# A change to a kernel

A Trainium2 kernel in raw Bass. Each change is traced through the code before it is run; then its result is given, and at the end why.

## The inputs

From the reference program:

~~~python
kernel_name = 'mk_flamingo_gated_d1_seqx_r8_d10e80'
~~~

The reference program's inputs, by name, type and shape:

~~~text
x: float32 [32, 64, 512]
ctx_4096: float32 [32, 64, 512]
g_xattn: float32 [1]
g_ffn: float32 [1]
L0_xattn_Wq: float32 [512, 4096]
L0_xattn_Wk: float32 [512, 1024]
L0_xattn_Wv: float32 [512, 1024]
L0_xattn_Wo: float32 [4096, 512]
L0_xattn_q_norm_w: float32 [128]
L0_xattn_k_norm_w: float32 [128]
L0_ffn_gate_w: float32 [513, 3]
L0_ffn_gate_b: float32 [3]
L0_ffn_w1: float32 [3, 512, 512]
L0_ffn_b1: float32 [3, 512]
L0_ffn_w2: float32 [3, 512, 512]
L0_ffn_b2: float32 [3, 512]
~~~

## The kernel

This version passes the check below. Parts that the changes do not touch are left out, as marked.

~~~python
import concourse.bass as bass
from concourse import mybir
from contextlib import ExitStack
B, S, D = 32, 64, 512
HEADS, KVH, HD = 32, 8, 128
GRP = HEADS // KVH
NE = 3
P = 128
CH = D // P
NB = P // S
CELLS = 4
QUARTERS = B // (NB * CELLS)
ITS = KVH // 2
NIT = QUARTERS * ITS
GATED = (QUARTERS - 1) * ITS
UNITS = 2 * CELLS
NUNIT = NIT * UNITS
# ... lines 18 to 29 left out
SETS = ((0, (QUARTERS - 1) * CELLS), ((QUARTERS - 1) * CELLS, CELLS))
# ... lines 31 to 33 left out
XBUF = 4
ROW_AT, ROWS = {}, 0
# ... lines 36 to 38 left out
def flamingo_block(nc, x, ctx_rows, g_xattn, g_ffn, wq, wk, wv, wo, qnw, knw, gate_w, gate_b, w1, b1, w2, b2, consts, x2_dram, p_dram, q_dram, out):
# ... lines 40 to 52 left out
    with es:
# ... lines 54 to 66 left out
        gw_sb = gw_all.rearrange("p (d e) -> p d e", e=NE)
# ... lines 68 to 115 left out
        hg = sb("hg", [P, n12, NE])
        hgt = sb("hgt", [P, 2, NE])
        gate_stat = sb("gate_stat", [P, 2, 6]), sb("gate_mom", [P, 5, 2]), sb("gate_mean", [P, 2]), sb("gate_vare", [P, 2]), sb("gate_minus", [P, 2])
        gate_mean, gate_vare = gate_stat[2:4]
        gate_rstd = sb("gate_rstd", [P, 2])
        gate_shift = sb("gate_shift", [P, 2])
        gw_sum = sb("gw_sum", [P, NE])
        gwl = sb("gwl", [P, NE])
        gb = sb("gb", [P, NE])
        slot_t = [sb(f"slot_t{k}", [1, 2 * n], i32) for k, n in enumerate(TILES)]
        pick_t = [sb(f"pick_t{k}", [1, 2 * n], i32) for k, n in enumerate(TILES)]
        def scratch(region, n):
# ... lines 128 to 140 left out
            out = {"rt": [take(n) for _ in range(19)], "r3": [take(n, NE) for _ in range(8)], "pick": take(2, n, NE),
                   "both": take(n, NE), "gate": take(n, NE), "own": take(2, n, NE),
# ... lines 143 to 158 left out
        after = sb("after", [P, 3 * 4 * PIECE])
        b2_sb, gw_late, set_two, junk_a, junk_d = (after[:, a:b] for a, b in (
            (0, NE * D), (NE * D, 2 * NE * D), (2 * NE * D, 3 * NE * D), (9 * D, 10 * D), (10 * D, 11 * D)))
        gw_late_v = gw_late.rearrange("p (d e) -> p d e", e=NE)
        homes = [scratch(y_free, SETS[0][1]), scratch(set_two, SETS[1][1])]
        def bank(name, n=1):
            return es.enter_context(nc.psum_tensor("ps_" + name, [P, n * 512], fp32))
        ps_q, ps_kv, ps_tq, ps_s, ps_tp, ps_o, ps_y = (bank(n, 2 if n == "kv" else 1) for n in ("q", "kv", "tq", "s", "tp", "o", "y"))
# ... lines 167 to 170 left out
        q_bank = [ps_kv1 if s in (5, 7) else ps_q[:, :] for s in range(UNITS)]
# ... lines 172 to 182 left out
        y_next, x2_out = sem("y_next"), sem("x2_out")
        q_done, kv_done, tk_done, s_done, o_done, y_done = (sem(n) for n in (
            "q_done", "kv_done", "k_transposed", "scores_done", "o_done", "y_done"))
        q_sq, q_eps, q_pow, q_set, q_turn, q_out, q_in = (sem(n) for n in (
# ... lines 187 to 191 left out
        pThi_set, pTlo_set, oThi_set, oTlo_set, y_added = (sem(n) for n in ("pT_hi_set", "pT_lo_set", "oT_hi_set", "oT_lo_set", "y_added"))
        g_stats, g_mom, g_eps, g_norm, g_pow, g_copy, g_dot, g_abs, w_sum, g_kept, gw_in, gw_in2, f_bias, b1_in, b2_in, s_rows = (sem(n) for n in (
            "gate_stats", "gate_moments", "gate_eps", "gate_rstd", "gate_shift", "gate_row_copied", "gate_dots", "gate_strength", "gate_w_sum", "gate_kept",
# ... lines 195 to 205 left out
        def wait(eng, s, value):
            if not isinstance(value, int) or value > 0:
                eng.wait_ge(s, value)
        def since(it, s, back):
            return not isinstance(it, int) or it * UNITS + s >= back
        def prep_stage(it, q):
            if q == QUARTERS - 1:
                return -UNITS
# ... lines 214 to 218 left out
        def piece_home(t, it, j):
            last = isinstance(it, int) and it == NIT - 1
# ... lines 221 to 225 left out
            if last:
                first = (kvt_hi if t is w_hi else kvt_lo)
# ... lines 228 to 256 left out
        def kvt_cell(t, par, cell):
            if isinstance(cell, int):
                v = t[:, (par * CELLS + cell) * TILE:(par * CELLS + cell + 1) * TILE]
            else:
                v = t[:, bass.ds(par * CELLS * TILE + cell * TILE, TILE)]
            return v.rearrange("p (c n) -> p c n", c=CH)
        def prep_dst(t, par, cell, src):
            v = kvt_cell(t, par, cell)
            if src == 1:
                return v[:, :, S:3 * S]
            return v.rearrange("p c (r s) -> p c r s", r=4)[:, :, 0:4:3, :]
        def as_fp32(a):
            return a.bitcast(fp32)
        def bank_rows(b, src):
            v = b.rearrange("p (c t) -> p c t", c=CH)
            return v if src == 1 else v.rearrange("p c (b s) -> p c b s", b=NB)
        first_bank = ((ps_y, ps_tp, ps_y, ps_y), (ps_tq, ps_s, ps_o, ps_o))
        def set_of(t):
            return (0, t) if t < TILES[0] else (1, t - TILES[0])
        def kind(n):
            return (n + n // 2) % 2
        def expert_of(eng, n):
            k, t = set_of(n // 2)
            eng.wait_ge(tab_set, k + 1)
            at = kind(n) * TILES[k] + t
            return eng.value_load(pick_t[k][0:1, at:at + 1], min_val=kind(n), max_val=kind(n) + 1)
        def iterations(eng, body):
            body(0, 0)
            with eng.Fori(1, ITS) as it:
                body(it, 0)
            for q in range(1, QUARTERS - 1):
                with eng.Fori(q * ITS, (q + 1) * ITS) as it:
                    body(it, q)
            with eng.Fori(GATED, NIT - 2) as it:
                body(it, QUARTERS - 1)
            body(NIT - 2, QUARTERS - 1)
            body(NIT - 1, QUARTERS - 1)
        def gated(it, q):
            if q in (1, 2):
                return ((it - ITS, it - q * ITS),)
            if q == QUARTERS - 1 and not isinstance(it, int):
# ... lines 298 to 304 stand in the diff
        block = es.enter_context(nc.Block())
        @block.sync
        def _(sp):
            def cols(t, c, n, first):
                return t[:, c, first:first + n] if isinstance(first, int) else t[:, c, bass.ds(first, n)]
            def load_piece(it, j):
                n = FIRST + it * TURNS + j
                gp, coming = ((it + k) % ITS if isinstance(it, int) else sp.snap((it + k) % ITS) for k in range(2))
                if not isinstance(it, int) or n >= FIRST + RING:
                    sp.wait_ge(w_lo_set, n - RING + 1 - FIRST_LO)
                else:
                    sp.wait_ge(first_lo if n % 2 else w_lo_set, n % RING // 2 + 1)
                dst = raw[:, j % RING, :]
                last = isinstance(it, int) and it == NIT - 1
                if j < 4:
                    src = cols(wq_v, j, PIECE, gp * (2 * PIECE) + PIECE)
                elif j < 8:
                    src = out_rows(gp * (2 * GRP) + j - 4)
                elif last and j < 12:
                    src = w1_v[:, j - 8, :]
                elif last and j < 16:
                    src = out_rows(gp * (2 * GRP) + GRP + j - 12)
                elif last:
                    src = w1_v[:, CH + j - 16, :] if j < 20 else w2_v[:, j - 20, :]
                elif j < 16:
                    if j < 12:
                        src = cols(wq_v, j - 8, PIECE, coming * (2 * PIECE))
                    else:
                        src = kv_src(j - 12, coming)
                        dst = dst.rearrange("p (c n) -> p c n", c=2)
                else:
                    src = out_rows(gp * (2 * GRP) + GRP + j - 16)
# ... lines 337 to 343 left out
            def row(t, cell):
                return t[:, cell, :] if isinstance(cell, int) else t[:, bass.ds(sp.snap(cell), 1), :].rearrange("p a d -> p (a d)")
            def load_x(it):
# ... lines 347 to 349 left out
                sp.dma_start(xrow, row(x_rows, p)).then_inc(xrow_in, 16)
            def load_ctx(it):
                p = it + CELLS
                sp.wait_ge(xn_set, p + 1)
                sp.dma_start(xrow, row(c_rows, p)).then_inc(crow_in, 16)
            def load_y(q):
                sp.wait_ge(x2_out, 16 * (q - 1))
                sp.wait_ge(g_kept, 1 + CELLS * (q - 1))
                sp.dma_start(y[:, q % 2 * CELLS:(q % 2 + 1) * CELLS, :], x_rows[:, q * CELLS:(q + 1) * CELLS, :]).then_inc(y_next, 16)
            def store_y(q):
                sp.wait_ge(y_added, (q + 1) * (UNITS * ITS))
# ... lines 361 to 376 left out
            def unit_loads(it, s):
                if since(it, s, 1):
                    turned = it * UNITS + s if isinstance(it, int) else sp.snap(it * UNITS + s)
                    get_q(turned, (s + 1) % 2)
                coming = [(it, j) for j in pieces_of(it, s + 1)] if s < UNITS - 1 else [(it + 1, j) for j in pieces_of(it + 1, 0)]
                if isinstance(it, int) and (it == 0 and s == 0 or it == NIT - 1 and s == UNITS - 1):
                    coming = []
                if since(it, s, 2):
                    turned = it * UNITS + s - 1 if isinstance(it, int) else sp.snap(it * UNITS + (s - 1))
# ... lines 386 to 388 left out
                if since(it, s, 2):
# ... lines 390 to 392 left out
            def iteration_loads(it, ctx=True, x=True, y_of=None):
                for s in range(UNITS):
                    unit_loads(it, s)
                    if y_of is not None and s == 2:
# ... lines 397 to 409 left out
            def store_tile(t):
                k, at = set_of(t)
                half = P // NB
                for b in range(NB):
                    r = sp.value_load(slot_t[k][0:1, NB * at + b:NB * at + b + 1], min_val=0, max_val=B - 1)
                    sp.wait_ge(t_y, 2 * t + 2)
                    wait(sp, t_out, 16 * (NB * t + b))
# ... lines 417 to 428 left out
            for s in range(UNITS):
                unit_loads(0, s)
                if s == 2:
                    load_x(0)
                    sp.dma_start(y[:, CELLS:2 * CELLS, :], x_rows[:, CELLS:2 * CELLS, :]).then_inc(y_next, 16)
# ... lines 434 to 440 left out
            with sp.Fori(1, ITS) as it:
                iteration_loads(it)
            iteration_loads(ITS)
            store_y(0)
            with sp.Fori(ITS + 1, 2 * ITS) as it:
                iteration_loads(it)
            iteration_loads(2 * ITS, y_of=2)
            store_y(1)
            with sp.Fori(2 * ITS + 1, GATED - 1) as it:
# ... lines 450 to 454 left out
            for s in range(UNITS):
                unit_loads(NIT - 2, s)
                if s == 0:
                    sp.wait_ge(g_kept, 1 + n12)
# ... lines 459 to 463 left out
            for s in range(UNITS):
# ... lines 465 to 494 left out
            sp.wait_ge(y_added, NUNIT)
# ... lines 496 to 510 left out
        def _(pool):
# ... lines 512 to 524 left out
            def gate_power(c, n):
                pool.wait_ge(g_eps, c + 1)
                pow_(gate_rstd[:, 0:n], gate_vare[:, 0:n], n).then_inc(g_norm, 1)
                pool.wait_ge(g_norm, c + 1)
                nc.gpsimd.tensor_tensor(gate_shift[:, 0:n], gate_stat[4][:, 0:n], gate_rstd[:, 0:n], ALU.mult).then_inc(g_pow, 1)
            def gate_keep(k, j):
                pool.wait_ge(g_dot, k * NE + NE)
# ... lines 532 to 535 left out
                nc.gpsimd.tensor_copy(hg[:, bass.ds(at, 1), :].rearrange("p a e -> p (a e)"), hgt[:, j, :]).then_inc(g_kept, 1)
            def iteration(it, q):
                for s in range(UNITS):
                    i = it * UNITS + s
# ... lines 540 to 553 left out
                    cells = gated(it, q)
                    if cells and s == stats_unit(q):
                        gate_power(it - ITS, len(cells))
                    for j, (k, _cell) in enumerate(cells):
                        if s == strength_unit(j):
                            gate_keep(k, j)
            nc.gpsimd.memset(hgt[:, :, :], 0.0).then_inc(g_kept, 1)
# ... lines 561 to 576 left out
        def _(act_e):
# ... lines 578 to 584 left out
            def q_part(i, s):
                act_e.wait_ge(q_done, i + 1)
                wait(act_e, q_out, 16 * i)
                for g in range(GRP):
                    last = nc.scalar.activation(q_blocks[:, g * HD:(g + 1) * HD], q_bank[s][:, g * HD:(g + 1) * HD], ACT.Square,
                                                accum_out=ssq[:, 0, g:g + 1])
                last.then_inc(q_sq, 1)
            def p_high(m):
                act_e.wait_ge(p_in, 64 * (m + 1))
                wait(act_e, o_done, m)
# ... lines 595 to 599 left out
            def put_q(i, half):
                act_e.wait_ge(q_turn, i + 1)
                act_e.dma_start(q_dram[half], q_blocks).then_inc(q_out, 16)
            def kv_part(it, c):
                act_e.wait_ge(kv_done, it * CELLS + c + 1)
                for b in range(NB):
                    for hh in range(2):
                        last = nc.scalar.activation(khat[:, b, hh, :], kv_all[:, 0, b, hh, :], ACT.Square,
                                                    accum_out=ssk[:, 0, b * 2 + hh:b * 2 + hh + 1])
                last.then_inc(k_sq, 1)
                nc.scalar.activation(v_hi[:, c, :, :, :], kv_all[:, 1, :, :, :], ACT.Copy, scale=tanh_x).then_inc(vhi_set, 1)
            def softmax(m):
                act_e.wait_ge(max_set, m + 1)
                wait(act_e, p_turn, m)
                for r in range(GRP):
                    last = nc.scalar.activation(prob[:, r, :], ps_s[:, r * HD:(r + 1) * HD], ACT.Exp,
                                                bias=nmax[:, r:r + 1], accum_out=rsum[:, r:r + 1])
                last.then_inc(exp_set, 1)
            def first_turned(cell, src):
                turned, hi_set = ((ctx_t, ctx_hi), (lat_t, lat_hi))[src]
                act_e.wait_ge(turned, cell + 1)
                nc.scalar.activation(prep_dst(kvt_hi, 0, cell, src), bank_rows(first_bank[src][cell][:, :], src), ACT.Copy).then_inc(hi_set, 1)
            def gate_strength(c, k, j, row):
# ... lines 623 to 625 left out
                nc.scalar.activation(xn, row, ACT.Abs, scale=gate_rstd[:, j:j + 1], bias=gate_shift[:, j:j + 1],
                                     accum_out=asum[:, bass.ds(act_e.snap(k), 1)]).then_inc(g_abs, 1)
            def iteration(it, q):
                start = isinstance(it, int) and it == 0
                for s in range(UNITS):
                    i = it * UNITS + s
                    if since(it, s, 2):
                        softmax(i - 2)
                    q_part(i, s)
                    if since(it, s, 3):
# ... lines 636 to 642 left out
                    for j, (k, cell) in enumerate(gated(it, q)):
                        if s == strength_unit(j):
                            at = act_e.snap(cell + (q - 1) % 2 * CELLS)
                            gate_strength(it - ITS, k, j, y[:, bass.ds(at, 1), :].rearrange("p a d -> p (a d)"))
# ... lines 647 to 653 left out
                    if since(it, s, 3):
# ... lines 655 to 662 left out
            def late_strength(c):
                act_e.wait_ge(l_norm, c + 1)
                wait(act_e, l_abs, c)
                nc.scalar.activation(junk_a, h[:, c, :], ACT.Abs, accum_out=asum[:, c:c + 1]).then_inc(l_abs, 1)
            def h_high(t):
                act_e.wait_ge(t_hturn, t + 1)
                wait(act_e, t_up, 2 * t - 2)
                nc.scalar.activation(hT_hi[t % 2], h_bank, ACT.Copy).then_inc(t_hhi, 1)
            def a_high(n):
                act_e.wait_ge(t_turn, n + 1)
                wait(act_e, t_down, n - 1)
                nc.scalar.activation(aT_hi[n % 2], turn_bank[n % 2], ACT.Copy).then_inc(t_ahi, 1)
            def functions(n):
                t, b = n // 2, n % 2
                act_e.wait_ge(t_b1, n + 1)
                wait(act_e, t_turn, n - 1)
# ... lines 679 to 681 left out
                for dst, f, on in (one[::-1], two[::-1], two, one)[n % 4]:
                    last = nc.scalar.activation(dst, t1[b], f, scale=on)
                last.then_inc(t_act, 1)
            act_e.dma_start(ident, consts[:, 0:P]).then_inc(s_cst, 16)
            act_e.dma_start(y[:, CELLS, :], c_rows[:, 0, :]).then_inc(c_in[0], 16)
            for k, a in enumerate((g_xattn, g_ffn)):
                act_e.dma_start(small[:, k:k + 1], a.partition_broadcast(P)).then_inc(s_par, 16)
            for k, a in enumerate((qnw, knw)):
# ... lines 690 to 741 left out
        def _(dve):
            V = nc.vector
            def moments(n, summed, squared, done, count, homes_=(bnst, mom, mean, vare)):
                bnst, mom, mean, vare = homes_[:4]
                stat = bnst[:, 0:n, :].rearrange("p c (k t) -> p c k t", k=2)
                dve.wait_ge(summed, count + 1)
                V.tensor_tensor(mom[:, 0, 0:n], stat[:, :, 0, 1], stat[:, :, 1, 1], ALU.add)
                V.tensor_tensor(mom[:, 1, 0:n], stat[:, :, 0, 1], stat[:, :, 1, 1], ALU.subtract)
                V.tensor_tensor(mom[:, 2, 0:n], stat[:, :, 0, 2], stat[:, :, 1, 2], ALU.add).then_inc(squared, 1)
                dve.wait_ge(squared, 2 * count + 1)
                V.tensor_scalar(mean[:, 0:n], mom[:, 0, 0:n], 0.5, None, ALU.mult)
                V.tensor_scalar(mom[:, 3, 0:n], mom[:, 2, 0:n], 1.0 / D, LN_EPS, ALU.mult, ALU.add)
                V.tensor_tensor(mom[:, 4, 0:n], mom[:, 1, 0:n], mom[:, 1, 0:n], ALU.mult).then_inc(squared, 1)
                dve.wait_ge(squared, 2 * count + 2)
                if len(homes_) > 4:
                    V.tensor_scalar(homes_[4][:, 0:n], mean[:, 0:n], -1.0, None, ALU.mult)
                V.scalar_tensor_tensor(vare[:, 0:n], mom[:, 4, 0:n], 0.25, mom[:, 3, 0:n], ALU.mult, ALU.add).then_inc(done, 1)
            def ln_stats(p, row):
                V.bn_stats(bnst[:, 0, :], row).then_inc(st_a, 1)
                moments(1, st_a, st_b, st_c, p)
            def ln_apply(p, row, dst):
                dve.wait_ge(ln_pow, p + 1)
                V.tensor_scalar(dst, row, mean[:, 0:1], rstd[:, 0:1], ALU.subtract, ALU.mult).then_inc(xn_set, 1)
# ... lines 765 to 768 left out
            def first_low(cell, src):
                hi_set, lo_set = ((ctx_hi, ctx_lo), (lat_hi, lat_lo))[src]
                dve.wait_ge(hi_set, cell + 1)
                V.tensor_tensor(prep_dst(kvt_lo, 0, cell, src), bank_rows(first_bank[src][cell][:, :], src),
                                as_fp32(prep_dst(kvt_hi, 0, cell, src)), ALU.subtract).then_inc(lo_set, 1)
# ... lines 774 to 788 left out
            def turn_q(i, s):
                dve.wait_ge(q_set, i + 1)
                turn_blocks(q_bank[s], q_blocks).then_inc(q_turn, 1)
# ... lines 792 to 794 left out
            def o_low(m):
                dve.wait_ge(oThi_set, m + 1)
                V.tensor_tensor(oT_lo[:, :, :, :], ps_o[:, :].rearrange("p (b g s) -> p g b s", b=NB, g=GRP),
                                as_fp32(oT_hi[:, :, :, :]), ALU.subtract).then_inc(oTlo_set, 1)
            def k_turned(it, c):
                dve.wait_ge(tk_done, it * CELLS + c + 1)
                V.tensor_scalar(kT[:, c, :, :, :].rearrange("p b h k -> p (b h k)"), ps_kv0, kw, None, ALU.mult).then_inc(kT_set, 1)
            def k_sum_v_low(it, c):
                n = it * CELLS + c + 1
                dve.wait_ge(k_sq, n)
                V.tensor_scalar(ssk[:, 1, :], ssk[:, 0, :], RMS_EPS * HD, None, ALU.add).then_inc(k_eps, 1)
                dve.wait_ge(vhi_set, n)
                V.scalar_tensor_tensor(v_lo[:, c, :, :, :], kv_all[:, 1, :, :, :], tanh_x, as_fp32(v_hi[:, c, :, :, :]),
                                       ALU.mult, ALU.subtract).then_inc(vlo_set, 1)
            def scale_k(it, c):
                dve.wait_ge(k_pow, it * CELLS + c + 1)
                V.tensor_tensor(khat[:, :, :, :], kv_all[:, 0, :, :, :],
                                ssk[:, 2, :].rearrange("p (b h) -> p b h", h=2).unsqueeze(3).to_broadcast([P, NB, 2, HD]),
                                ALU.mult).then_inc(k_set, 1)
            def row_max(m):
                dve.wait_ge(s_done, m + 2)
                V.tensor_reduce(nmax[:, :], ps_s[:, :].rearrange("p (r k) -> p r k", r=GRP), AX.X, ALU.max,
                                negate=True).then_inc(max_set, 1)
            def normalise(m):
                dve.wait_ge(exp_set, m + 1)
                V.reciprocal(rinv[:, :], rsum[:, :]).then_inc(inv_set, 1)
                dve.wait_ge(inv_set, m + 1)
                V.tensor_tensor(prob, prob, rinv[:, :].unsqueeze(2).to_broadcast([P, GRP, HD]), ALU.mult).then_inc(p_set, 1)
            def turn_p(m):
                dve.wait_ge(p_set, m + 1)
                wait(dve, p_out, 16 * m)
                turn_blocks(ps_tp[:, :], p_blocks).then_inc(p_turn, 1)
            def add_y(m, slot):
                dve.wait_ge(y_done, m + 1)
                yt = y[:, slot, :] if isinstance(slot, int) else y[:, bass.ds(slot, 1), :].rearrange("p a d -> p (a d)")
                V.tensor_tensor(yt, ps_y[:, :], yt, ALU.add).then_inc(y_added, 1)
# ... lines 831 to 841 stand in the diff
                    dve.wait_ge(y_added, cell + (q * (UNITS * ITS) - CELLS + 1))
                    if not j:
                        dve.wait_ge(g_kept, k + 1)
                if e or j:
                    dve.wait_ge(g_dot, k * NE + e)
                V.tensor_scalar(ps_tq[:, :], row, 1.0, None, ALU.mult).then_inc(g_copy, 1)
                dve.wait_ge(g_copy, k * NE + (e + 1))
                V.tensor_tensor_reduce(out=ps_tq[:, :], in0=ps_tq[:, :], in1=gw_sb[:, :, e], scale=1.0, scalar=0.0,
                                       op0=ALU.mult, op1=ALU.add, accum_out=hgt[:, j, e:e + 1]).then_inc(g_dot, 1)
            def gate_weights(k):
                dve.wait_ge(gw_in, 16)
                V.tensor_reduce(gw_sum[:, :], gw_sb.rearrange("p d e -> p e d"), AX.X, ALU.add).then_inc(w_sum, 1)
            links = [0]
            def link(ins):
                links[0] += 1
                ins.then_inc(chain, 1)
                dve.wait_ge(chain, links[0])
            def bc(a):
                return a.unsqueeze(2).to_broadcast([P, a.shape[1], NE])
            def be(a, n):
                return a.unsqueeze(1).to_broadcast([P, n, NE])
            def router_sums(k):
                G, n = homes[k], SETS[k][1]
                dve.wait_ge(r_sum, k + 1)
                dve.wait_ge(x2_out, 48)
                V.tensor_scalar(G["rt"][0], sum_bank[k][:, 0:n], 1.0 / ((S - VIS) * D), None, ALU.mult)
                V.tensor_scalar(G["rt"][1], sum_bank[k][:, n:2 * n], 1.0 / (VIS * D), 1e-8, ALU.mult, ALU.add).then_inc(r_taken, 1)
            def router_logits(k):
                G, n = homes[k], SETS[k][1]
                rt, r3 = G["rt"], G["r3"]
                dve.wait_ge(r_taken, 2 * k + 1)
                dve.wait_ge(f_bias, 32)
                if k:
                    dve.wait_ge(l_dot, CELLS * NE)
                else:
                    dve.wait_ge(g_kept, 1 + n12)
# ... lines 878 to 891 left out
            def router_scores(k):
                G = homes[k]
# ... lines 894 to 898 left out
            def router_top(k):
                G = homes[k]
                rt, r3, pick = G["rt"], G["r3"], G["pick"]
                score, rank = r3[5], r3[6]
                s0, s1, s2 = (score[:, :, e] for e in range(NE))
# ... lines 904 to 913 left out
                V.tensor_scalar(G["both"], rank, 2.0, None, ALU.not_equal)
                link(V.tensor_scalar(pick[:, 1, :, :], rank, 1.0, None, ALU.is_equal))
                V.tensor_reduce(rt[12], score, AX.X, ALU.max).then_inc(r_top, 1)
            def router_gates(k):
                G = homes[k]
# ... lines 919 to 927 left out
            def picked(k):
# ... lines 929 to 931 left out
                V.tensor_copy(G["own"], b[:, 0:2 * n * NE].rearrange("p (k c e) -> p k c e", k=2, c=n))
                at = [2 * n * NE + half * n * NE for half in range(2)]
                for half in range(2):
                    all_ = b[0:32, at[half]:at[half] + n * NE].rearrange("p (c e) -> p c e", e=NE)
                    last = V.tensor_copy(G["eq"][:, half, 0:n], all_[:, :, 0])
                    last = V.tensor_copy(G["eq"][:, half, n:2 * n], all_[:, :, 2])
                last.then_inc(r_taken, 1)
# ... lines 939 to 973 left out
                link(V.tensor_tensor(G["eq"], across(G["cls"], 2), along(row_of("classes"), m), ALU.is_equal))
                link(V.tensor_reduce(G["count"], G["eq"], AX.X, ALU.add))
                link(V.tensor_tensor(G["odds"], along(G["count"], n), across(row_of("odds")[:, 0:n], 2), ALU.is_equal))
                link(V.tensor_reduce(G["odd"], G["odds"], AX.X, ALU.add))
                V.scalar_tensor_tensor(G["pad0"], G["cls"], 0.0, G["odd"][:, 0:1].to_broadcast([32, m]), ALU.is_ge, ALU.mult)
                V.scalar_tensor_tensor(G["pay"], G["cls"], 32.0, row_of(f"batch{k}"), ALU.mult, ALU.add)
                link(V.scalar_tensor_tensor(G["pad1"], G["cls"], 1.0, G["odd"][:, 1:2].to_broadcast([32, m]), ALU.is_ge, ALU.mult))
                link(V.tensor_tensor(G["slot"], G["rank"], G["pad0"], ALU.add))
                link(V.tensor_tensor(G["slot"], G["slot"], G["pad1"], ALU.add))
            def sort_place(k):
                G, n, m, slots = homes[k], SETS[k][1], 2 * SETS[k][1], 2 * TILES[k]
                link(V.tensor_tensor(G["square"], across(G["slot"], slots), along(row_of("slots")[:, 0:slots], m), ALU.is_equal))
                link(V.tensor_tensor(G["square"], G["square"], across(G["pay"], slots), ALU.mult))
                link(V.tensor_reduce(G["row0"][:, 1:], G["square"], AX.X, ALU.add))
            def sort_tables(k):
                G, slots, tiles = homes[k], 2 * TILES[k], TILES[k]
                for a, b in (("row0", "row1"), ("row1", "row2")):
                    old, new = G[a], G[b]
                    link(V.scalar_tensor_tensor(G["gap"][:, 1:], old[:, 2:], 0.0, old[:, 1:slots], ALU.is_equal, ALU.mult))
                    V.tensor_copy(new[:, 1:2], old[:, 1:2])
                    link(V.tensor_tensor(new[:, 2:], old[:, 2:], G["gap"][:, 1:], ALU.add))
                v = G["row2"][:, 1:]
                link(V.tensor_scalar(G["one"], v, 32.5, None, ALU.is_gt))
                link(V.scalar_tensor_tensor(G["two"], v, 64.5, G["one"], ALU.is_gt, ALU.add))
                link(V.scalar_tensor_tensor(G["gap"], G["two"], -32.0, v, ALU.mult, ALU.add))
                first = lambda a: a[0:1, :]
                by_tile = first(G["two"]).rearrange("p (t b) -> p t b", b=NB)[:, :, 0]
                V.tensor_scalar(slot_t[k][:, :], first(G["gap"]), -1.0, None, ALU.add)
                V.tensor_scalar(pick_t[k][:, 0:tiles], by_tile, 0.0, None, ALU.is_equal)
                V.tensor_scalar(pick_t[k][:, tiles:2 * tiles], by_tile, 1.5, 1.0, ALU.is_lt, ALU.add).then_inc(tab_set, 1)
            chain_steps = {(NIT - 2, 0): (gate_weights,), (NIT - 2, 1): (router_sums,), (NIT - 2, 2): (router_logits,), (NIT - 2, 3): (router_scores, router_top), (NIT - 2, 4): (picked,),
# ... lines 1005 to 1017 stand in the diff
                p, gp = it + CELLS, (it % ITS if isinstance(it, int) else dve.snap(it - q * ITS))
                if isinstance(it, int):
                    before = (it * UNITS - CELLS + 2 * UNITS * ITS) // (UNITS * ITS) % 2 * CELLS
                elif q == 0:
                    before = 0
                else:
                    before = dve.snap((it * UNITS - CELLS) // (UNITS * ITS) % 2 * CELLS)
                for s in range(UNITS):
# ... lines 1026 to 1031 stand in the diff
                        dve.wait_ge(xrow_in, it * 16 + 16)
                        ln_stats(p, xrow)
                    if s == prep + 1:
# ... lines 1035 to 1041 stand in the diff
                    if 1 <= s <= CELLS:
                        k_turned(it, s - 1)
                    sum_q(i)
                    if since(it, s, 3):
                        p_low(i - 3)
                    if start and s in (1, 2):
                        first_low(s + 1, 0)
                    scale_q(i, s)
# ... lines 1050 to 1059 stand in the diff
                    for step in chain_steps.get((it, s), ()) if isinstance(it, int) else ():
                        if step not in behind_k:
                            step(0)
                    if s == prep + 3:
                        par = (q + 1) % 2
# ... lines 1065 to 1077 stand in the diff
                        if step in behind_k:
                            step(0)
                    if start and s == 0:
                        first_low(1, 0)
# ... lines 1082 to 1090 stand in the diff
                wait(dve, t_hturn, t - 1)
                rows = xt[t % XBUF]
                V.tensor_scalar(hx[t % 2], rows[:, 0:D], rows[:, MEAN:MEAN + 1], rows[:, RSTD:RSTD + 1],
                                ALU.subtract, ALU.mult).then_inc(t_hx, 1)
            def first_piece_low(n):
                dve.wait_ge(w_hi_set, n + 1)
                V.tensor_tensor(first_home(w_lo, n), first_raw(n), as_fp32(first_home(w_hi, n)), ALU.subtract).then_inc(first_lo, 1)
            first_ln(0)
            first_piece_low(1)
            first_low(0, 1)
            first_piece_low(3)
            first_low(0, 0)
            first_piece_low(5)
            first_piece_low(7)
            dve.wait_ge(s_par, 64)
            V.tensor_tensor(small[:, 7:8], small[:, 4:5], small[:, 5:6], ALU.mult).then_inc(s_prod, 1)
            dve.wait_ge(s_prod, 1)
            V.tensor_scalar(kw, small[:, 7:8], float(HD) ** 0.5, None, ALU.mult).then_inc(s_kw, 1)
            dve.wait_ge(s_kw, 1)
            first_ln(1)
            first_low(1, 1)
            dve.wait_ge(s_tanh, 1)
            iterations(dve, iteration)
            halves = [y[:, par * CELLS:(par + 1) * CELLS, :] for par in range(2)]
            def h_low(t):
                dve.wait_ge(t_hhi, t + 1)
                V.tensor_tensor(hT_lo[t % 2], h_bank, as_fp32(hT_hi[t % 2]), ALU.subtract).then_inc(t_hlo, 1)
            def a_low(n):
                dve.wait_ge(t_ahi, n + 1)
                V.tensor_tensor(aT_lo[n % 2], turn_bank[n % 2], as_fp32(aT_hi[n % 2]), ALU.subtract).then_inc(t_alo, 1)
            chosen = {}
            def add_b1(n):
                chosen[n] = expert_of(dve, n)
                dve.wait_ge(t_up, n + 1)
                wait(dve, t_act, n - 1)
                V.tensor_tensor(t1[n % 2], up_bank[n % 2], b1_sb[:, bass.ds(chosen[n] * D, D)], ALU.add).then_inc(t_b1, 1)
            def add_functions(n):
                dve.wait_ge(t_act, n + 1)
                V.tensor_tensor(f_one[n % 2], f_one[n % 2], f_two[n % 2], ALU.add).then_inc(t_sum, 1)
            def gate_col(n):
                k = GB if kind(n) else GA
                return xt[n // 2 % XBUF][:, k:k + 1]
            def add_b2(n):
                rows = xt[n // 2 % XBUF][:, 0:D]
                dve.wait_ge(t_hx, n // 2 + 1)
                wait(dve, t_b2, n if n % 2 else 0)
                V.scalar_tensor_tensor(rows, b2_sb[:, bass.ds(chosen.pop(n) * D, D)], gate_col(n), rows, ALU.mult, ALU.add).then_inc(t_b2, 1)
            def add_expert(n):
                rows = xt[n // 2 % XBUF][:, 0:D]
                dve.wait_ge(t_down, n + 1)
# ... lines 1141 to 1150 stand in the diff
            add_b1(0)
            dve.wait_ge(q_out, 16 * N)
            h_rows(1)
            o_low(N - 3)
            row_max(N - 1)
            p_low(N - 2)
            normalise(N - 1)
            turn_p(N - 1)
            add_y(N - 3, CELLS + 1)
            o_low(N - 2)
            h_low(1)
            add_functions(0)
            dve.wait_ge(p_out, 16 * N)
            add_b1(1)
            add_y(N - 2, CELLS + 2)
            a_low(0)
            add_functions(1)
            p_low(N - 1)
            add_b1(2)
            h_rows(2)
            o_low(N - 1)
            a_low(1)
            dve.wait_ge(b2_in, 16)
            add_b2(0)
            add_b2(1)
            add_functions(2)
            def late_stats(k):
                dve.wait_ge(y_added, NUNIT)
                for c in range(CELLS):
                    last = V.bn_stats(bnst[:, c, :], y_last[:, c, :])
                last.then_inc(l_stats, 1)
                moments(CELLS, l_stats, l_mom, l_eps, 0)
# ... lines 1183 to 1191 left out
            def late_dots(c):
                def dots(k):
                    dve.wait_ge(gw_in2, 16)
                    dve.wait_ge(l_norm, c + 1)
                    for e in range(NE):
                        wait(dve, l_dot, c * NE + e)
# ... lines 1198 to 1205 left out
            for n in range(2, STEPS + 2):
# ... lines 1207 to 1218 left out
                if n == 2:
                    add_y(N - 1, CELLS + 3)
                if 2 < n < STEPS:
                    add_functions(n)
                for part_of in later.get(n, ()):
                    part_of(1)
        @block.tensor
        def _(pe):
            mm = nc.tensor.matmul
            def split_product(out, pairs, each=None):
                n = len(pairs)
                for k, (a_hi_, a_lo_, b_hi_, b_lo_) in enumerate(pairs):
                    if each is not None:
# ... lines 1232 to 1234 left out
                    last = mm(out, a_lo_, b_hi_, start=False, stop=k == n - 1)
                return last
            def turn_into(bank, rows, done):
                for c in range(CH):
                    last = nc.tensor.transpose(bank[:, c * P:(c + 1) * P], rows[:, c * P:(c + 1) * P], ident)
                last.then_inc(done, 1)
# ... lines 1241 to 1246 left out
            def turn_k(it, c):
                pe.wait_ge(vlo_set, it * CELLS + c + 1)
                pe.wait_ge(k_set, it * CELLS + c + 1)
                for k in range(2 * NB):
                    last = nc.tensor.transpose(ps_kv0[:, k * P:(k + 1) * P], khat[:, k // 2, k % 2, :], ident)
                last.then_inc(tk_done, 1)
            def project_kv(b, par, c_):
                hi, lo = kvt_cell(kvt_hi, par, c_), kvt_cell(kvt_lo, par, c_)
                rows = lambda t, c: t[:, c, b * 2 * S:(b + 1) * 2 * S]
                return split_product(ps_kv1 if b else ps_kv0, [
                    (rows(hi, c), rows(lo, c), w_slot(w_hi, KV + c), w_slot(w_lo, KV + c)) for c in range(CH)])
            def weigh_v(m, s):
                pe.wait_ge(pTlo_set, m + 2)
                wait(pe, oTlo_set, m)
                c, hh = s % CELLS, s // CELLS
                for b in range(NB):
                    last = split_product(ps_o[:, b * GRP * S:(b + 1) * GRP * S], [
                        (v_hi[:, c, b, hh, :], v_lo[:, c, b, hh, :], pT_hi[:, b, :], pT_lo[:, b, :])])
                last.then_inc(o_done, 1)
            def scores(m, s):
                pe.wait_ge(q_in, 64 * (m + 1))
                wait(pe, exp_set, m)
                c, hh = s % CELLS, s // CELLS
                for r in range(GRP):
                    last = mm(ps_s[:, r * HD:(r + 1) * HD], qT[:, r * P:(r + 1) * P], kT[:, c, r // 2, hh, :], start=True, stop=True)
                last.then_inc(s_done, 1)
            def project_o(m, s):
                pe.wait_ge(oTlo_set, m + 1)
                wait(pe, y_added, m)
                flat = lambda t, h: t[:, h, :, :].rearrange("p b s -> p (b s)")
                w = O0 if s < CELLS else O1
                split_product(ps_y[:, :], [(flat(oT_hi, h), flat(oT_lo, h), w_slot(w_hi, w + h), w_slot(w_lo, w + h))
                                           for h in range(GRP)]).then_inc(y_done, 1)
            def first_chunk(c):
                pe.wait_ge(first_lo if c % 2 else w_lo_set, c // 2 + 1)
            def turn_rows(it, i, s, q):
                p = it + CELLS
                if s == prep_stage(it, q) + 2:
                    pe.wait_ge(xn_set, p + 1)
                    pe.wait_ge(ctx_lo, p)
                    if q:
                        pe.wait_ge(q_turn, i + 1)
                    turn_into(ps_tq, xn, lat_t)
                if s == prep_stage(it, q) + 3:
                    pe.wait_ge(crow_in, it * 16 + 16)
                    pe.wait_ge(lat_lo, p + 1)
                    turn_into(ps_tq, xrow, ctx_t)
            def strength_sums(k):
                n = SETS[k][1]
                pe.wait_ge(s_masks, 16)
                pe.wait_ge(l_abs if k else g_abs, n)
                mm(sum_bank[k][:, 0:n], m_text, asum[:, 0:n], start=True, stop=True)
                mm(sum_bank[k][:, n:2 * n], m_vis, asum[:, 0:n], start=True, stop=True).then_inc(r_sum, 1)
            def picks(k):
                n = SETS[k][1]
                pe.wait_ge(r_top, k + 1)
                pick, both = homes[k]["pick"], homes[k]["both"].rearrange("p c e -> p (c e)")
                mm(sum_bank[k][:, 0:2 * n * NE], m_first, pick.rearrange("p k c e -> p (k c e)"), start=True, stop=True)
                for b in range(NB):
                    at = 2 * n * NE + b * n * NE
                    last = mm(sum_bank[k][0:32, at:at + n * NE], m_first[:, b * S:b * S + 32], both, start=True, stop=True)
                last.then_inc(r_pick, 1)
            def iteration(it, q):
                start, last_but_one = (isinstance(it, int) and it == k for k in (0, NIT - 2))
                par, prep, p = q % 2, prep_stage(it, q), it + CELLS
                for s in range(UNITS):
                    i = it * UNITS + s
                    if s == 0:
                        if not start:
                            pe.wait_ge(w_lo_set, it * TURNS - FIRST_LO)
                            pe.wait_ge(lat_lo, (q + 1) * CELLS)
                            pe.wait_ge(ctx_lo, p if q < QUARTERS - 1 else NIT)
                    if s == CELLS:
                        pe.wait_ge(w_lo_set, it * TURNS + 12 - FIRST_LO)
                    if start and s < CELLS:
                        pe.wait_ge(lat_lo, s + 1)
                    if s == 5:
                        pe.wait_ge(vlo_set, it * CELLS + CELLS)
                        pe.wait_ge(k_set, it * CELLS + CELLS)
                    elif 1 <= s <= CELLS:
                        pe.wait_ge(q_turn, i)
                    elif since(it, s, 2):
                        pe.wait_ge(q_turn, i - 1)
# ... lines 1330 to 1333 left out
                    if start and s in (1, 2):
                        pe.wait_ge(c_in[s + 1], 16)
                        wait(pe, ctx_lo, s if s == 2 else 1)
# ... lines 1337 to 1339 left out
                    if s < CELLS:
                        if s == 0:
# ... lines 1342 to 1344 left out
                            if not start:
                                pe.wait_ge(q_turn, i)
# ... lines 1347 to 1349 left out
                        wait(pe, kT_set, it * CELLS + s)
# ... lines 1351 to 1362 left out
                    if last_but_one and s == 1:
                        pe.wait_ge(ctx_lo, NIT)
                        pe.wait_ge(g_dot, n12 * NE)
                        strength_sums(0)
                    if since(it, s, 4):
# ... lines 1368 to 1371 left out
                        project_o(i - 4, (s - 4) % UNITS)
                    if last_but_one and s == CELLS:
                        picks(0)
                    if since(it, s, 3):
                        weigh_v(i - 3, (s - 3) % UNITS)
                    if start:
                        turn_rows(it, i, s, q)
                    if since(it, s, 1):
                        if 1 <= s <= CELLS:
                            pe.wait_ge(kT_set, it * CELLS + s)
                        scores(i - 1, (s - 1) % UNITS)
# ... lines 1383 to 1389 left out
            def up(n):
                chosen[n] = expert_of(pe, n)
                pe.wait_ge(t_hlo, n // 2 + 1)
                wait(pe, t_b1, n - 1)
# ... lines 1394 to 1399 left out
            def turn_h(t):
                pe.wait_ge(t_hx, t + 1)
                wait(pe, t_hlo, t)
                turn_into(h_bank, hx[t % 2], t_hturn)
            def turn_act(n):
                pe.wait_ge(t_sum, n + 1)
                wait(pe, t_alo, n - 1)
                turn_into(turn_bank[n % 2], f_one[n % 2], t_turn)
            def down(n):
                pe.wait_ge(t_alo, n + 1)
                wait(pe, t_y, n - 1)
# ... lines 1411 to 1418 left out
            pe.wait_ge(q_turn, N - 1)
# ... lines 1420 to 1425 left out
            pe.wait_ge(q_turn, N)
# ... lines 1427 to 1439 left out
            for n in range(3, STEPS + 2):
# ... lines 1441 to 1450 left out
                if n == 11:
                    pe.wait_ge(y_added, N)
# ... lines 1453 to 1458 left out
def kernel(**inputs):
# ... lines 1460 to 1465 left out
    rows = {"ids": np.arange(24), "slots": np.arange(26), "odds": np.arange(1, 24, 2), "classes": np.array([-1, 0])}
    for k, (first, cells) in enumerate(SETS):
        rows[f"batch{k}"] = 33 + np.concatenate([NB * (first + np.arange(cells)) + b for b in range(NB)])
    rows = np.concatenate([rows[name] for name in ROW_AT])
    consts = np.concatenate([np.eye(P), same & late, same & ~late, same & (n[:, None] % S == 0),
                             np.broadcast_to(rows, (P, ROWS))], axis=1).astype(np.float32)
# ... lines 1472 to 1486 left out
~~~

## The check

Each version is built for the chip and then run in the instruction-level simulator with its race detector on. The run must end, and the outputs must be finite and agree with the reference within bounds. A version can fail by a data race, a semaphore race, a deadlock, NaN or inf, wrong values, a read of memory that it has not written, or a refusal by the build. The simulator fills memory that was never written with NaN and refuses most reads of bytes that still belong to an earlier tile.

## Change 1, to the kernel above

~~~diff
--- before.py
+++ after.py
@@ -298,7 +298,7 @@
                 return tuple((it * 2 - (2 * GATED - 2 * CELLS) + j, it * 2 - 2 * GATED + j) for j in range(2))
             return ()
         def stats_unit(q):
-            return 2 if q < QUARTERS - 1 else 3
+            return 1 if q < QUARTERS - 1 else 3
         def strength_unit(j):
             return CELLS + j
         N = NUNIT
@@ -831,11 +831,13 @@
             def gate_row(q, cell):
                 at = dve.snap(cell + (q - 1) % 2 * CELLS)
                 return y[:, bass.ds(at, 1), :].rearrange("p a d -> p (a d)")
-            def gate_stats(c, rows):
-                for j, row in enumerate(rows):
-                    last = V.bn_stats(gate_stat[0][:, j, :], row)
-                last.then_inc(g_stats, 1)
-                moments(len(rows), g_stats, g_mom, g_eps, c, gate_stat)
+            def gate_row_stats(q, k, j, row, cell):
+                if not j:
+                    dve.wait_ge(y_added, cell + (q * (UNITS * ITS) - CELLS + 1))
+                    dve.wait_ge(g_kept, k + 1)
+                ins = V.bn_stats(gate_stat[0][:, j, :], row)
+                if q < QUARTERS - 1 or j:
+                    ins.then_inc(g_stats, 1)
             def gate_dot(q, k, j, e, row, cell):
                 if e == 0:
                     dve.wait_ge(gw_in, 16)
@@ -1005,13 +1007,18 @@
                            (NIT - 1, 0): (router_gates, row_stats), (NIT - 1, 1): (sort_rank,), (NIT - 1, 2): (sort_slots,),
                            (NIT - 1, 3): (sort_place, sort_tables)}
             behind_k = (router_scores, router_top)
-            one_cell = {(1, False): ((0, 0),), (2, True): ((0, 1),), (3, True): ((0, 2),)}
-            two_cells = {(1, True): ((0, 0),), (1, False): ((0, 1),), (2, True): ((0, 2),), (2, False): ((1, 0), (1, 1)), (3, True): ((1, 2),)}
-            def gate_dots(it, q, s, early):
+            one_cell = {1: ((0, None), (0, 0)), 2: ((0, 1),), 3: ((0, 2),)}
+            two_cells = {1: ((0, 0), (0, 1), (0, None)), 2: ((0, 2), (1, 0), (1, None)), 3: ((1, 1), (1, 2))}
+            def gate_parts(it, q, s):
                 cells = gated(it, q)
-                for j, e in (one_cell if len(cells) == 1 else two_cells).get((s, early), ()) if cells else ():
+                for j, e in (one_cell if len(cells) == 1 else two_cells).get(s, ()) if cells else ():
                     k, cell = cells[j]
-                    gate_dot(q, k, j, e, gate_row(q, cell), cell)
+                    if e is None:
+                        gate_row_stats(q, k, j, gate_row(q, cell), cell)
+                    else:
+                        gate_dot(q, k, j, e, gate_row(q, cell), cell)
+                if cells and s == stats_unit(q):
+                    moments(len(cells), g_stats, g_mom, g_eps, it - ITS, gate_stat)
             def iteration(it, q):
                 start, final = (isinstance(it, int) and it == k for k in (0, NIT - 1))
                 prep = prep_stage(it, q)
@@ -1026,6 +1033,15 @@
                     i = it * UNITS + s
                     if since(it, s, 2):
                         row_max(i - 2)
+                    if since(it, s, 5):
+                        if s < 5:
+                            add_y(i - 5, before + (s + 3) % CELLS)
+                        else:
+                            if s == 5:
+                                wait(dve, y_next, q * 16)
+                            add_y(i - 5, q % 2 * CELLS + s - 5)
+                    if since(it, s, 4):
+                        o_low(i - 4)
                     if start and s == 1:
                         first_ln(3)
                     if s == prep:
@@ -1035,7 +1051,6 @@
                         if q:
                             dve.wait_ge(g_kept, it + (1 - ITS))
                         ln_apply(p, xrow, xn)
-                    gate_dots(it, q, s, True)
                     if since(it, s, 2):
                         normalise(i - 2)
                         turn_p(i - 2)
@@ -1050,10 +1065,7 @@
                     turn_q(i, s)
                     if start and s == 0:
                         first_ln(2)
-                    gate_dots(it, q, s, False)
-                    cells = gated(it, q)
-                    if cells and s == stats_unit(q):
-                        gate_stats(it - ITS, [gate_row(q, cell) for _k, cell in cells])
+                    gate_parts(it, q, s)
                     if s == prep + 2:
                         par = (q + 1) % 2
                         rows_turned(p, prep_dst(kvt_hi, par, gp, 1), prep_dst(kvt_lo, par, gp, 1), 1)
@@ -1065,13 +1077,6 @@
                         rows_turned(p, prep_dst(kvt_hi, par, gp, 0), prep_dst(kvt_lo, par, gp, 0), 0)
                     if s < CELLS:
                         k_sum_v_low(it, s)
-                    if since(it, s, CELLS):
-                        if s < CELLS:
-                            add_y(i - CELLS, before + s)
-                        else:
-                            if s == CELLS:
-                                wait(dve, y_next, q * 16)
-                            add_y(i - CELLS, q % 2 * CELLS + s - CELLS)
                     if s < CELLS:
                         scale_k(it, s)
                     for step in chain_steps.get((it, s), ()) if isinstance(it, int) else ():
@@ -1082,9 +1087,7 @@
                         first_low(2, 1)
                     if start and s == 1:
                         first_low(3, 1)
-                    if since(it, s, 3):
-                        o_low(i - 3)
-                    if final and s == UNITS - 2:
+                    if final and s == UNITS - 1:
                         h_rows(0)
             def h_rows(t):
                 dve.wait_ge(xt_in[t % XBUF], 32 * (t // XBUF + 1))
@@ -1141,10 +1144,12 @@
                 dve.wait_ge(t_b2, n // 2 * 2 + 2)
                 wait(dve, t_y, n if n % 2 else 0)
                 V.scalar_tensor_tensor(rows, down_bank[n % 2], gate_col(n), rows, ALU.mult, ALU.add).then_inc(t_y, 1)
+            o_low(N - 4)
             row_max(N - 2)
             h_low(0)
             normalise(N - 2)
             turn_p(N - 2)
+            add_y(N - 5, CELLS + 3)
             p_low(N - 3)
             add_y(N - 4, CELLS + 0)
             dve.wait_ge(b1_in, 16)
~~~

### Trace

1. The diff, in order.
 - `stats_unit`: 2 becomes 1 for quarters 1 and 2, and quarter 3 keeps 3. It moves Pool's `gate_power` and DVE's moments (`g_stats`, `g_mom`, `g_eps`).
 - `gate_stats` becomes `gate_row_stats`, one `bn_stats` per row into `gate_stat[0][:, j, :]`.
 - The tables lose the early/late key. `gate_parts` runs dots (`ps_tq`, `g_copy`, `g_dot`) and statistics after `turn_q`.
 - `add_y` moves from i-4 late to i-5 at the top (`ps_y`, `y`, `y_added`).
 - `o_low` moves from i-3 at the end to i-4 at the top (`ps_o`, `oT_lo`, `oTlo_set`).
 - `h_rows(0)` moves from the final unit 6 to unit 7.
 - The tail gains `o_low(N - 4)` and `add_y(N - 5, CELLS + 3)`.

2. Constants: UNITS=8, ITS=4, QUARTERS=4, NIT=16, GATED=12, N=128.

3. Does the later `o_low` lock PE and DVE? In PE unit i, `project_o(i - 4)` needs `oTlo_set` >= i-3 and `y_added` >= i-4, and `weigh_v(i - 3)` needs `oTlo_set` >= i-3. DVE unit i gives both at its top: `add_y(i-5)` makes `y_added` i-4, then `o_low(i-4)` makes `oTlo_set` i-3. Before those, DVE waits in `row_max(i-2)` for scores issued in PE unit i-1. `add_y(i-5)` waits for `project_o(i-5)`, also PE unit i-1, which needs `o_low(i-5)` from DVE unit i-1. Every need points back, so there is no cycle in the steady state. The `s_done, m + 2` threshold implies one increment from omitted lines, and the diff leaves that count alone.

4. Are `oT_hi` and `oT_lo` still safe? ACT's next high part follows `o_done` of unit m+1. `weigh_v(m+1)` waits for `oTlo_set` >= m+1, after `o_low(m)` has read `ps_o` and `oT_hi`. `project_o(m)` is issued before `weigh_v(m+1)`, and the Trainium skill's TensorE page says matmuls complete in program order. The `o_done` increment therefore also covers `project_o(m)`'s reads.

5. First trips of `add_y`: at it=0, s=5, i=5 the call is `add_y(0, 0)`. At it=1, s=0, m=3 and the slot is before+3; at s=1..4, m=4..7 and the cells are 0..3. At s=5, m=8 takes cell 0. At it=4, s=0..4, m=27..31 all belong to quarter 0, and `before` computed from it*8-4=28 names parity 0. At it=15, s=7, m=122 is slot 4+2. The tail adds 123 in CELLS+3, then 124 in CELLS+0, so no cell is skipped or repeated.

6. The `y_next` wait: the first `add_y` of quarter q is now at s=5, and `wait(dve, y_next, q * 16)` stands at s==5 before it. `store_y(0)` waits for `y_added` >= 32, reached at DVE unit 36 instead of 35. SP issues it after all loads of iteration 4 (units 32..39), so the added unit is served.

7. Does a gated row get read before its last add? At q=1, it=4, s=1, i=33, the top has run `add_y(28)`, so `y_added`=29. `gate_row_stats` waits for 0+32-4+1=29. At q=3, it=12, cell 0 needs 93 and unit 97 has added m=92. Cell 1 at s=2 needs 94; unit 98 has added m=93, and dot (1,0) performs that wait before (1,None). At it=13 cells 2 and 3 are long complete.

8. Statistics counts: for q=1 and 2, one increment per iteration gives 1..8 against `count+1` with count=it-4. At it=12, j=0 gives none and j=1 gives the ninth; at it=13, the tenth. `moments` waits for 9 and 10. VectorE is strict FIFO, so the j=1 increment covers the j=0 write. Moments at s=1 (one row) and s=3 (two rows) follow their `bn_stats`.

9. Reuse of `gate_vare` and `gate_minus`: moments come one unit earlier. `gate_row_stats` now carries `dve.wait_ge(g_kept, k + 1)`, which for j=0 means the keep of k-1 is done, after that cell's power on Pool. In the one-row case statistics precede dot (0,0), and the new wait supplies what that dot supplied before. Whether the keep also covers ACT's Abs is in omitted lines, but the same threshold stands ahead of the moments as before.

10. Pool's `gate_power` at unit 1 waits for `g_eps`. DVE reaches that increment without needing a later Pool result, since of Pool's results `gate_parts` waits only for earlier keeps. `k_sum_v_low` follows. No cycle.

11. Dot order: quarter 3 runs e=0,1,2 of row 0, then 0,1,2 of row 1, matching `g_dot >= k * NE + e` (24..26, then 27..29). Each product finishes before the next copy into `ps_tq`.

12. Can a dot now meet PE's transpose in `ps_tq`? In quarters 1 and 2, dot e=2 moved from before `turn_q` to after it in unit 3. `turn_rows` writes `ps_tq` at s == prep+2 behind `q_turn >= i+1`, for this bank. If prep is 1, that is unit 3 and the new dot is unordered with the transpose. If prep is 2, it is unit 4, and `turn_q` of unit 4 follows the dot. Apart from quarter 3's `-UNITS`, the return values of `prep_stage` are left out. The `i + 1` wait would be spare for prep 2, which keeps this risk real. Quarter 3 has no such transposes.

13. Final part: `h_rows(0)` only moves later, and `turn_h` waits for `t_hx`. In the tail `o_low(N-4)` comes first and `row_max(N-2)` has its scores from PE unit 127. `h_low(0)` precedes `add_y(N-5)`, while `project_o(N-4)` needs that add. This locks only if PE issues `project_o(N-4)` before `turn_h(0)`, and that order is in omitted lines. The printed `q_turn, N - 1` wait, ahead of the one for N, fits an early `turn_h`.

14. Operands: `bn_stats` still reads SBUF rows into the same `gate_stat`, with no new memory or dtype.

15. Weighing: counts, slots and the main pipeline close. The riskiest access is dot e=2 in `ps_tq` at unit 3; `pe.wait_ge(q_turn, i + 1)` closes it if the turn stage is unit 4. No printed line proves a fault, so a pass is forecast with limited confidence. A PSUM race is the first alternative, a tail deadlock the second.

Verdict before the run: it passes the check (chance of passing: 57 in 100).

### Result

The version failed with a data race.

~~~text
PsumBankConflict: PSUM bank conflict (core 0): PE WRITE(ps_tq) and the earlier DVE WRITE(ps_tq) both use PSUM bank 3, partitions 0-31, and nothing orders them: the earlier instruction is DVE instruction #526 and engine PE is only synchronized with DVE instructions through #525.
Prior Instruction I-7705 : DVE TensorScalarPtr wait:S[gate_dots]>=R[DVE_tmp_7640] out=[dt.float32@ps_tq_set:[[512, 128], [1, 512]]] in=[dt.float32@y_set:R[DVE_tmp_7632][[4096, 128], [1, 512]], 1] op0=AluOpType.mult reverse0=False op1=AluOpType.bypass reverse1=False apply_transpose=False is_tensor_scalar_addr=False is_scalar_tensor_tensor=False is_tensor_tensor_scan=False negate_second_output=False  update:S[gate_row_copied]++1
Current Instruction I-12035 :  PE Matmult wait:S[q_blocks_turned]>=R[PE_tmp_12032] out=[dt.float32@ps_tq_set:[[512, 128], [1, 128]]] in=[dt.float32@cst_set:[[224, 128], [1, 128]], dt.float32@rows5_set+512:[[2560, 128], [1, 128]]] start_tensor_calc=True stop_tensor_calc=True is_transpose=True tile_size=(128, 128) tile_position=(0, 0) 
~~~

## Trying a fix

Step 12 found it for likely `prep` 1: DVE #526 is the `ps_tq` copy of dot (0, 2); PE's transpose waits only on `q_blocks_turned`, reaching #525. For that wait to cover it, that dot must precede unit 3's `turn_q`; placing it in unit 2 keeps the merged `gate_parts` structure.

~~~diff
--- before.py
+++ after.py
@@ -1008,5 +1008,5 @@
                            (NIT - 1, 3): (sort_place, sort_tables)}
             behind_k = (router_scores, router_top)
-            one_cell = {1: ((0, None), (0, 0)), 2: ((0, 1),), 3: ((0, 2),)}
+            one_cell = {1: ((0, None), (0, 0)), 2: ((0, 1), (0, 2))}
             two_cells = {1: ((0, 0), (0, 1), (0, None)), 2: ((0, 2), (1, 0), (1, None)), 3: ((1, 1), (1, 2))}
             def gate_parts(it, q, s):
~~~

Both remaining `ps_tq` dots now stand before unit 3's `turn_q`, so the transpose's `q_turn >= i + 1` wait covers them. The order e=0, 1, 2 and the counts of `g_copy` and `g_dot` stay the same, and Pool needs them only at unit 4. Quarter 3 has no such transposes. The main risk is a hidden second fault: the tail's `h_low(0)` before `add_y(N - 5)` could lock if PE issues `project_o(N - 4)` first. Chance of passing: 77 in 100.

The patched version failed with a data race.

~~~text
PsumBankConflict: PSUM bank conflict (core 0): PE WRITE(ps_tq) and the earlier DVE WRITE(ps_tq) both use PSUM bank 3, partitions 0-31, and nothing orders them: the earlier instruction is DVE instruction #526 and engine PE is only synchronized with DVE instructions through #525. Two engines may not access one 2048-byte PSUM bank within the same 32-partition quadrant at the same time, reads included and whether or not their bytes overlap (here partitions 0-127 on DVE and 0-127 on PE): the bank is one single-ported RAM per partition and the hardware does not arbitrate. On trn2 the NEFF runs to completion and NRT reports TRAINIUM_NC_ERROR_TYPE_PSUM_COLLISION (NRT_EXEC_COMPLETED_WITH_ERR, code 1004), a colliding read can return corrupted data and a colliding Activation or DVE write is mostly dropped; measured for every pairing of a PE write, an Activation read or write and a DVE read or write in one block, clean across quadrants and across banks. Order the two with a semaphore wait, or put them on different banks. (neuron-cc's scheduler fences such pairs, in a pass concourse does not run;
~~~

### A second try, on top of the first

The first try mended the wrong place: the bank, DVE #526 and the bound #525 are unchanged although dot (0, 2) left unit 3. The clashing copy is therefore dot (0, 1) in unit 2, the first `ps_tq` write after that unit's `turn_q`. PE's transpose in `turn_rows` waits for `q_turn >= i + 1`, which reaches that `turn_q` and nothing behind it. So `prep` is likely 0 and the transpose belongs to unit 2. Change 1 set this off by dropping the early key that put dot (0, 1) before `turn_q`; the first try's dot (0, 2) stood in the same place. Both dots must precede unit 2's `turn_q`. Placing them behind dot (0, 0) in unit 1 keeps the single `gate_parts` call. Quarter 3 has no such transpose and needs no edit.

~~~diff
--- before.py
+++ after.py
@@ -1008,5 +1008,5 @@
                            (NIT - 1, 3): (sort_place, sort_tables)}
             behind_k = (router_scores, router_top)
-            one_cell = {1: ((0, None), (0, 0)), 2: ((0, 1), (0, 2))}
+            one_cell = {1: ((0, None), (0, 0), (0, 1), (0, 2))}
             two_cells = {1: ((0, 0), (0, 1), (0, None)), 2: ((0, 2), (1, 0), (1, None)), 3: ((1, 1), (1, 2))}
             def gate_parts(it, q, s):
~~~

All three dots now precede unit 2's `turn_q`, so `q_turn >= i + 1` covers them whether the transpose is in unit 2 or 3. Their waits on `g_kept`, `g_copy` and `g_dot` are met by earlier keeps or by DVE itself, and the counts do not change. `moments` comes later within unit 1, which only delays `g_eps`. The remaining risk is a fault hidden until now, chiefly the tail order of `h_low(0)` and `add_y(N - 5)`. Chance of passing: 80 in 100.

The patched version passed the check.

The run confirms that the race is gone and the tail does not lock; the patched version was not run on a chip. The patch cures the fault, but packs three dots into unit 1 and gives up their spread over units 1 to 3. "Both dots must precede unit 2's `turn_q`" is too strong: a wait for dot e=1's `g_dot` count before the latent turn in `turn_rows`, and one for dot e=2's before the context turn, would also order them. "Mended the wrong place" also goes too far: with stage 0 the context turn is in unit 3, and its own printed waits reach DVE no further than `lat_lo`, from unit 2's `rows_turned`. Dot e=2 in unit 3 was therefore exposed too. The first try put it before that increment, which covered it there but left both dots open to the latent turn. Both tries guessed at `prep_stage`'s left-out values.

## Why change 1 failed

The deciding rule, in the message and the Trainium skill's PSUM page, is that two engines on one bank and quadrant must be ordered. Before the change, the early dots preceded their unit's `turn_q` and, in unit 3, `k_turned`, so PE's `q_turn` and `kT_set` waits covered them. On a chip the run would end with `PSUM_COLLISION`, and could give wrong values, if the two accesses overlap.

The trace in hindsight. Step 12 reached the right bank and wait but weighed only stage values 1 and 2 and only dot e=2. It never tried 0, where the latent turn is in unit 2 and dot e=1, also moved from before `turn_q` to after it, is exposed. It also passed over the context turn. The first try took over that reading, and its run refuted it.

The old entry `(2, True): ((0, 1),)` beside the new `2: ((0, 1),)`, with `q_turn, i + 1`, showed that the old protection was an order on the DVE queue which the diff removed. Step 12 itself noted that the wait would be spare at stage 2. That made stage 2 the less likely reading, yet step 15 forecast a pass on it.

Step 13's tail deadlock did not occur in the patched version, which leaves that order alone. The counts in steps 5 to 8 hold.

To carry over. When work on a shared PSUM bank is moved past the instruction whose semaphore guarded it, recheck every other engine's wait on that semaphore for each moved piece. If one wait would be needed under one reading and idle under another, treat it as needed.
